# A change to a kernel

A Trainium2 kernel in Tile for eight cores. Each change is traced through the code before it is run; then its result is given, and at the end why.

## The inputs

From the reference program:

~~~python
kernel_name = 'mk_adaln_d1_jaxref_r4_538580'
~~~

The reference program's inputs, by name, type and shape, before any split over the cores:

~~~text
L0_attn_x: bfloat16 [16, 512, 256]
L0_attn_ln1_g: bfloat16 [256]
L0_attn_ln1_b: bfloat16 [256]
L0_attn_ln2_g: bfloat16 [256]
L0_attn_ln2_b: bfloat16 [256]
L0_attn_W_qkv: bfloat16 [256, 768]
L0_attn_W_O: bfloat16 [256, 256]
L0_attn_b_O: bfloat16 [256]
L0_attn_W_ug: bfloat16 [256, 384]
L0_attn_b_ug: bfloat16 [384]
L0_attn_B_w: bfloat16 [256, 128]
L0_attn_A: bfloat16 [128]
L0_attn_C_w: bfloat16 [128, 256]
L0_attn_mlp_W1: bfloat16 [256, 1024]
L0_attn_mlp_b1: bfloat16 [1024]
L0_attn_mlp_W2: bfloat16 [1024, 256]
L0_attn_mlp_b2: bfloat16 [256]
L0_ffn_gate_w: bfloat16 [256, 8]
L0_ffn_dense_1_w: bfloat16 [8, 1024, 256]
L0_ffn_dense_1_b: bfloat16 [8, 1024]
L0_ffn_dense_2_w: bfloat16 [8, 256, 512]
L0_ffn_dense_2_b: bfloat16 [8, 256]
L0_c: bfloat16 [16, 256]
L0_wmod: bfloat16 [256, 1536]
~~~

## The kernel

This version passes the check below.

~~~python
import contextlib
import concourse.bass as bass
from concourse import mybir
from concourse.libnrt import (
    PhysicalAddress, TRN2_NUM_CORES_PER_NODE, get_dma_mask_from_physical, logical_to_physical_core_id)
AX = ("core_a", "core_b", "hbm")
ACT = mybir.ActivationFunctionType
ALU = mybir.AluOpType
XX = mybir.AxisListType.X
BF = mybir.dt.bfloat16
F32 = mybir.dt.float32
I32 = mybir.dt.int32
U32 = mybir.dt.uint32
D = 256
NT = 8
CAP = 384
G1 = 128
G2 = CAP - G1
ROWS = 1024
PW = 130
NEG = -1.0e30
NP = 4
EPS = 1e-5
def input_shard_spec():
    return {"L0_attn_x": (AX, None, None), "L0_c": (AX, None)}
def kernel(tc, ins, outs):
    nc = tc.nc
    P = lambda n: ins["L0_attn_" + n]
    Q = lambda n: ins["L0_ffn_" + n]
    x, out = P("x"), outs[0]
    pid = nc.sync.partition_id()
    dsp = nc.dram_tensor("dispatch_rows", [8 * ROWS, PW], I32)
    yrt = nc.dram_tensor("returned_rows", [2 * 1024, D], BF)
    with (
        tc.sbuf_pool(name="const", bufs=1) as cp,
        tc.sbuf_pool(name="big", bufs=1) as bp,
        contextlib.ExitStack() as phs,
        tc.psum_pool(name="pssc", bufs=3) as pssc,
        tc.psum_pool(name="pssm", bufs=2) as pssm,
    ):
        def sc_tile(n=1024, dt=F32):
            return pssc.tile([128, n], dt, name="sc")
        def sm_tile(n=512, dt=F32):
            return pssm.tile([128, n], dt, name="sm")
        p1 = phs.enter_context(tc.sbuf_pool(name="ph1", bufs=1))
        wp = phs.enter_context(tc.sbuf_pool(name="work1", bufs=2))
        p0 = contextlib.ExitStack()
        pz = p0.enter_context(tc.sbuf_pool(name="ph0", bufs=1))
        xs = p1.tile([128, NT, D], BF, name="xs")
        rowc = cp.tile([4, 128], BF, name="rowc")
        rowa = cp.tile([4, 128], BF, name="rowa")
        mhalf = cp.tile([128, 8], F32, name="mhalf")
        nc.gpsimd.memset(mhalf[:], -0.5)
        ident = cp.tile([128, 128], BF, name="ident")
        nc.vector.memset(ident[:], 0.0)
        nc.gpsimd.affine_select(out=ident[:], in_=ident[:], compare_op=ALU.not_equal, fill=1.0, base=0,
                                pattern=[[-1, 128]], channel_multiplier=1)
        warm = cp.tile([128, 8], F32, name="warm")
        nc.scalar.activation(out=warm[:], in_=mhalf[:], func=ACT.Tanh)
        rowb = cp.tile([14, 128], BF, name="rowb")
        def load_row(eng, dst, r, ap, n):
            eng.dma_start(out=dst[r:r + n, :], in_=ap)
        load_row(nc.sync, rowc, 0, ins["L0_c"].rearrange("b (k p) -> (b k) p", p=128), 4)
        nc.sync.dma_start(out=xs[:, 0:4, :], in_=x[0].rearrange("(t p) d -> p t d", p=128))
        wmod = pz.tile([128, 2, 1536], BF, name="wmod")
        wmv = ins["L0_wmod"].rearrange("(k p) n -> p k n", p=128)
        nc.scalar.dma_start(out=wmod[:, :, 0:512], in_=wmv[:, :, 0:512])
        wqkv = p1.tile([128, 2, 768], BF, name="wqkv")
        nc.scalar.dma_start(out=wqkv[:], in_=P("W_qkv").rearrange("(k p) n -> p k n", p=128))
        load_row(nc.sync, rowa, 0, P("ln1_g").rearrange("(k p) -> k p", p=128), 2)
        load_row(nc.sync, rowa, 2, P("ln1_b").rearrange("(k p) -> k p", p=128), 2)
        nc.sync.dma_start(out=xs[:, 4:8, :], in_=x[1].rearrange("(t p) d -> p t d", p=128))
        rowloads = [(0, P("ln2_g"), 2), (2, P("ln2_b"), 2), (4, P("b_ug")[0:128], 1), (5, P("A"), 1), (6, P("mlp_b1"), 8)]
        for r, ap, n in rowloads:
            load_row(nc.sync, rowb, r, ap.rearrange("(k p) -> k p", p=128), n)
        i_c, i_g1, i_b1 = 0, 4, 6
        i_g2, i_b2, i_bu, i_A, i_m1 = 8, 10, 12, 13, 14
        bw = p1.tile([128, 2, 128], BF, name="bw")
        nc.sync.dma_start(out=bw[:], in_=P("B_w").rearrange("(k p) n -> p k n", p=128))
        wug = p1.tile([128, 2, 384], BF, name="wug")
        nc.sync.dma_start(out=wug[:], in_=P("W_ug").rearrange("(k p) n -> p k n", p=128))
        nc.sync.dma_start(out=wmod[:, :, 512:1536], in_=wmv[:, :, 512:1536])
        w1m = p1.tile([128, 2, 1024], BF, name="w1m")
        nc.sync.dma_start(out=w1m[:], in_=P("mlp_W1").rearrange("(k p) n -> p k n", p=128))
        w2m = p1.tile([128, 8, D], BF, name="w2m")
        nc.sync.dma_start(out=w2m[:], in_=P("mlp_W2").rearrange("(k p) n -> p k n", p=128))
        wo = p1.tile([128, 2, D], BF, name="wo")
        nc.sync.dma_start(out=wo[:], in_=P("W_O").rearrange("(k p) n -> p k n", p=128))
        cw = p1.tile([128, D], BF, name="cw")
        nc.sync.dma_start(out=cw[:], in_=P("C_w")[:, :])
        rb = p1.tile([128, 3, D], BF, name="rb")
        nc.vector.memset(rb[:], 0.0)
        nc.sync.dma_start(out=rb[0:1, 1, :], in_=P("b_ug")[128:384].rearrange("(a n) -> a n", a=1))
        nc.sync.dma_start(out=rb[0:1, 0, :], in_=P("b_O").rearrange("(a n) -> a n", a=1))
        nc.sync.dma_start(out=rb[0:1, 2, :], in_=P("mlp_b2").rearrange("(a n) -> a n", a=1))
        gw = cp.tile([128, 2, 8], BF, name="gw")
        nc.sync.dma_start(out=gw[:], in_=Q("gate_w").rearrange("(k p) n -> p k n", p=128))
        b2r = cp.tile([128, D], BF, name="b2r")
        nc.vector.memset(b2r[:], 0.0)
        nc.sync.dma_start(out=b2r[0:8, :], in_=Q("dense_2_b")[:, :])
        b1r = cp.tile([128, 1024], BF, name="b1r")
        nc.vector.memset(b1r[:], 0.0)
        nc.sync.dma_start(out=b1r[0:8, :], in_=Q("dense_1_b")[:, :])
        b1n = p1.tile([32, 256], BF, name="b1n")
        nc.sync.dma_start(out=b1n[:], in_=Q("dense_1_b").rearrange("e (c n) -> (e c) n", c=4))
        w1t = [bp.tile([128, 2, 2, 512], BF, name=f"w1t{e}") for e in range(8)]
        w2t = [bp.tile([128, 4, D], BF, name=f"w2t{e}") for e in range(8)]
        for e in range(8):
            v1 = Q("dense_1_w")[e].rearrange("(f two) d -> two f d", two=2)
            for gv in range(2):
                nc.sync.dma_start_transpose(out=w1t[e][:, :, gv, :], in_=v1[gv])
            nc.sync.dma_start_transpose(out=w2t[e][:], in_=Q("dense_2_w")[e])
        xnT = p1.tile([128, 2, 64 + 1024], BF, name="xnT")
        nc.vector.memset(xnT[:, :, 0:64], 0.0)
        wq = p1.tile([128, 2, 2, 4, 4, 32], BF, name="wq")
        nc.gpsimd.memset(wq[:].rearrange("p a b c d e -> p (a b c d e)"), 0.0)
        kone_b = cp.tile([2, 4, 32], BF, name="kone_b")
        nc.vector.memset(kone_b[:], 0.0)
        nc.vector.memset(kone_b[:, :, 16:17], 1.0)
        mq = p1.tile([128, 4, 128], BF, name="mq")
        nc.vector.memset(mq[:], 0.0)
        mk = p1.tile([128, 8, 64], BF, name="mk")
        nc.vector.memset(mk[:], 0.0)
        kT = p1.tile([128, 4, 64 + 1024], BF, name="kT")
        nc.vector.memset(kT[:, :, 0:64], 0.0)
        mts = [p1.tile([128, 4, 4, 32], BF, name=f"mt{i}") for i in range(2)]
        for m in mts:
            nc.vector.memset(m[:].rearrange("p a b c -> p (a b c)"), 0.0)
        va = p1.tile([128, 2, 8, 16, 17], BF, name="va")
        nc.vector.memset(va[:, :, :, :, 16:17], 1.0)
        ones = cp.tile([128, 128], BF, name="ones")
        nc.vector.memset(ones[:], 1.0)
        vec = cp.tile([128, 22], F32, name="vec")
        tps = sm_tile(1024, BF)
        nc.tensor.transpose(tps[:, 0:4], rowc[:], ident[0:4, 0:4])
        ch = cp.tile([128, 4], F32, name="ch")
        nc.scalar.mul(ch[:], tps[:, 0:4], 0.5)
        tpk = sm_tile(1024, BF)
        nc.tensor.transpose(tpk[:, 0:2], kone_b[:].rearrange("p a b -> p (a b)"), ident[0:2, 0:2])
        kone = cp.tile([128, 1], F32, name="kone")
        nc.scalar.copy(kone[:], tpk[:, 0:1])
        th_ = cp.tile([128, 4], F32, name="th_")
        nc.scalar.activation(out=th_[:], in_=ch[:], func=ACT.Tanh)
        scb = pz.tile([128, 2, 4, 128], BF, name="scb")
        for i in range(4):
            nc.scalar.activation(out=scb[:, 0, i, :], in_=th_[:, i:i + 1].broadcast_to([128, 128]), func=ACT.Identity,
                                 scale=ch[:, i:i + 1], bias=ch[:, i:i + 1])
        mod0 = pz.tile([128, 2, 2 * D], F32, name="mod0")
        mod = p1.tile([128, 2, 3 * D], F32, name="mod")
        def modulate(b, n):
            pm = sm_tile()
            i = 0
            for hl in range(2 if n else 1):
                for k in range(2):
                    nc.tensor.matmul(pm[:], scb[:, hl, 2 * b + k, :], wmod[:, k, n * 512:(n + 1) * 512], start=(i == 0), stop=(i == (3 if n else 1)))
                    i += 1
            return pm
        def clamp_gate(dst, src):
            ab = wp.tile([128, D], F32, name="fa", bufs=4)
            nc.scalar.activation(out=ab[:], in_=src, func=ACT.Abs)
            nc.scalar.copy(dst, src)
            nc.gpsimd.tensor_scalar(out=dst, in0=dst, scalar1=0.0, scalar2=2.0, op0=ALU.is_ge, op1=ALU.mult)
            nc.gpsimd.tensor_scalar(out=dst, in0=dst, scalar1=-1.0, scalar2=None, op0=ALU.add)
            nc.gpsimd.tensor_scalar(out=ab[:], in0=ab[:], scalar1=0.25, scalar2=None, op0=ALU.max)
            nc.gpsimd.tensor_tensor(out=dst, in0=dst, in1=ab[:], op=ALU.mult)
        sa, ca = [mod0[:, :, i * D:(i + 1) * D] for i in range(2)]
        ga, sb, cb = [mod[:, :, i * D:(i + 1) * D] for i in range(3)]
        for b in range(2):
            pm = modulate(b, 0)
            nc.scalar.activation(out=ca[:, b, :], in_=pm[:, 256:512], func=ACT.Copy, bias=1.0)
            nc.scalar.copy(sa[:, b, :], pm[:, 0:256])
        tpa = sm_tile(1024, BF)
        nc.tensor.transpose(tpa[:, 0:4], rowa[:], ident[0:4, 0:4])
        nc.vector.tensor_copy(vec[:, 4:8], tpa[:, 0:4])
        pows = []
        def ln_stats(src, n):
            st = wp.tile([128, n, 6], F32, name="st")
            mv = wp.tile([128, n, 2], F32, name="mv", bufs=4)
            rstd = wp.tile([128, n], F32, name="rstd", bufs=4)
            for i in range(n):
                nc.vector.bn_stats(out=st[:, i, :], in_=src(i))
                nc.vector.bn_aggr(out=mv[:, i, :], in_=st[:, i, :])
            nc.vector.tensor_scalar(out=rstd[:], in0=mv[:, :, 1], scalar1=EPS, scalar2=None, op0=ALU.add)
            pows.append(nc.gpsimd.tensor_tensor(out=rstd[:], in0=rstd[:], in1=mhalf[:, 0:n], op=ALU.pow))
            return mv[:, :, 0], rstd
        def ada(out_, src, mean, rstd, scale, shift):
            t_ = wp.tile([128, D], F32, name="fa", bufs=4)
            nc.vector.scalar_tensor_tensor(out=t_[:], in0=src, scalar=mean, in1=scale, op0=ALU.subtract, op1=ALU.mult)
            nc.vector.scalar_tensor_tensor(out=out_, in0=t_[:], scalar=rstd, in1=shift, op0=ALU.mult, op1=ALU.add)
        hbf = p1.tile([128, NT, D], BF, name="hbf")
        qT = p1.tile([128, 4, 1024], BF, name="qT")
        stT = p1.tile([128, 1024], BF, name="stT")
        oT = p1.tile([128, 2, 1024], BF, name="oT")
        xo = bp.tile([128, NT, D], F32, name="xo")
        x1 = xo
        h2T = p1.tile([128, 2, 1024], BF, name="h2T")
        lg = cp.tile([128, NT, 8], F32, name="lg")
        mall = cp.tile([128, NT, 8], BF, name="mall")
        gbk = cp.tile([128, 2, D], F32, name="gbk")
        scatters = []
        ln1 = []
        def front_ln(b):
            t0 = 4 * b
            first_ = [ln_stats(lambda i: xs[:, t0 + 2 * hf + i, :], 2) for hf in range(2)]
            tp = [sm_tile(1024, BF) for _ in range(2)]
            second_ = []
            for hf in range(2):
                mean, rstd = first_[hf]
                for i in range(2):
                    ada(hbf[:, t0 + 2 * hf + i, :], xs[:, t0 + 2 * hf + i, :], mean[:, i:i + 1], rstd[:, i:i + 1], ca[:, b, :], sa[:, b, :])
                second_.append(ln_stats(lambda q: hbf[:, t0 + 2 * hf + q, :], 2))
            for i in range(4):
                mean, rstd = second_[i // 2]
                xh1 = wp.tile([128, D], BF, name="xb", bufs=3)
                nc.vector.tensor_scalar(out=xh1[:], in0=hbf[:, t0 + i, :], scalar1=mean[:, i % 2:i % 2 + 1], scalar2=rstd[:, i % 2:i % 2 + 1], op0=ALU.subtract, op1=ALU.mult)
                for k in range(2):
                    nc.tensor.transpose(tp[k][:, i * 128:(i + 1) * 128], xh1[:, k * 128:(k + 1) * 128], ident[:])
            c0 = 64 + 512 * b
            for k in range(2):
                if b == 0 and k:
                    nc.vector.tensor_scalar(out=xnT[:, k, c0:c0 + 512], in0=tp[k][:, 0:512], scalar1=vec[:, i_g1 + k:i_g1 + k + 1],
                                            scalar2=vec[:, i_b1 + k:i_b1 + k + 1], op0=ALU.mult, op1=ALU.add)
                else:
                    nc.scalar.activation(out=xnT[:, k, c0:c0 + 512], in_=tp[k][:, 0:512], func=ACT.Identity,
                                         scale=vec[:, i_g1 + k:i_g1 + k + 1], bias=vec[:, i_b1 + k:i_b1 + k + 1])
        front_ln(0)
        for qk in range(2):
            for k in range(2):
                nc.gpsimd.tensor_copy(
                    wq[:, qk, k, :, :, 0:16],
                    wqkv[:, k, qk * 256:(qk + 1) * 256].rearrange("p (g j d) -> p g j d", g=4, j=4))
        for hf in range(2):
            r = mq[64 * hf:64 * hf + 64]
            nc.gpsimd.affine_select(out=r, in_=r, compare_op=ALU.is_gt, fill=NEG, base=0,
                                    pattern=[[0, 4], [1, 128]], channel_multiplier=-1)
            nc.gpsimd.affine_select(out=r, in_=r, compare_op=ALU.is_ge, fill=NEG, base=64,
                                    pattern=[[0, 4], [-1, 128]], channel_multiplier=1)
        nc.gpsimd.memset(mq[0:64, 0, 0:64], NEG)
        with tc.issue_after(pows[3].ins):
            nc.gpsimd.affine_select(out=mk[:], in_=mk[:], compare_op=ALU.is_gt, fill=NEG, base=0,
                                    pattern=[[0, 8], [-1, 64]], channel_multiplier=1)
            nc.gpsimd.affine_select(out=mk[:], in_=mk[:], compare_op=ALU.is_ge, fill=NEG, base=64,
                                    pattern=[[0, 8], [1, 64]], channel_multiplier=-1)
            nc.gpsimd.memset(mk[0:64, 0, :], NEG)
        tpr = sm_tile(1024, BF)
        nc.tensor.transpose(tpr[:, 0:14], rowb[:], ident[0:14, 0:14])
        nc.vector.tensor_copy(vec[:, 8:22], tpr[:, 0:14])
        abc = p1.tile([128, 512], F32, name="abc")
        with tc.issue_after(pows[3].ins):
            nc.gpsimd.tensor_copy(abc[:], vec[:, i_A:i_A + 1].broadcast_to([128, 512]))
        def front_qk(b, gs):
            c0 = 512 * b
            rhs = lambda k: xnT[:, k, 64 + c0:64 + c0 + 512]
            for g in gs:
                pq = sc_tile()
                for qk in range(2):
                    for k in range(2):
                        nc.tensor.matmul(pq[:, 512 * qk:512 * qk + 512], wq[:, qk, k, g].rearrange("p a b -> p (a b)"), rhs(k), start=(k == 0), stop=(k == 1))
                nc.scalar.mul(qT[:, g, c0:c0 + 512], pq[:, 0:512], 0.25)
                nc.scalar.activation(out=kT[:, g, 64 + c0:64 + c0 + 512], in_=pq[:, 512:1024], func=ACT.Identity, bias=kone[:], scale=1.0)
        def front_v(b):
            c0 = 512 * b
            for par in range(2):
                pvv = sc_tile()
                for s in range(4):
                    a = c0 + 128 * s + 64 * par
                    for k in range(2):
                        nc.tensor.matmul(pvv[:, 256 * s:256 * s + 256], xnT[:, k, a:a + 128], wqkv[:, k, 512:768], start=(k == 0), stop=(k == 1))
                nc.scalar.copy(
                    va[:, par, 4 * b:4 * b + 4, :, 0:16], pvv[:].rearrange("p (s h d) -> p s h d", s=4, h=16))
        def front_ssm(b):
            c0 = 512 * b
            rhs = lambda k: xnT[:, k, 64 + c0:64 + c0 + 512]
            pd = sm_tile()
            for k in range(2):
                nc.tensor.matmul(pd[:], bw[:, k, :], rhs(k), start=(k == 0), stop=False)
            for k in range(2):
                nc.tensor.matmul(pd[:], wug[:, k, 0:128], rhs(k), start=False, stop=(k == 1))
            dr = p1.tile([128, 512], F32, name="dr")
            nc.scalar.activation(out=dr[:], in_=pd[:], func=ACT.Identity, bias=vec[:, i_bu:i_bu + 1], scale=1.0)
            nc.vector.tensor_tensor_scan(out=stT[:, c0:c0 + 512], data0=abc[:], data1=dr[:], initial=0.0, op0=ALU.mult, op1=ALU.add)
        osbs = [p1.tile([128, 4, 16, 16], BF, name=f"osb{b}") for b in range(2)]
        def attn_max(b, g, jp):
            c0 = 512 * b
            mt = mts[g % 2]
            ps = sc_tile()
            for jj in range(2):
                nc.tensor.matmul(ps[:, jj * 512:(jj + 1) * 512], ident[:], mq[:].rearrange("p a b -> p (a b)"), start=True, stop=False, skip_group_check=True)
            for w in range(4):
                for half in range(2):
                    for jj in range(2):
                        j = 2 * jp + jj
                        qa = c0 + 128 * w + 64 * half
                        nc.tensor.matmul(
                            ps[64 * half:64 * half + 64, jj * 512 + w * 128: jj * 512 + w * 128 + 128],
                            qT[32 * j:32 * j + 32, g, qa:qa + 64],
                            kT[32 * j:32 * j + 32, g, qa:qa + 128],
                            start=False, stop=(w == 3 and half == 1), skip_group_check=True, tile_position=(32 * j, 64 * half))
            nc.vector.tensor_reduce(out=mt[:, :, 2 * jp:2 * jp + 2, 16].rearrange("p w j -> p j w"),
                                    in_=ps[:].rearrange("p (j w k) -> p j w k", j=2, w=4),
                                    axis=XX, op=ALU.max, negate=True)
        def attn_sub(b, g):
            c0 = 512 * b
            mt = mts[g % 2]
            pt = sm_tile(1024, BF)
            for w in range(4):
                nc.tensor.transpose(pt[:, w * 128:(w + 1) * 128], mt[:, w].rearrange("p a b -> p (a b)"), ident[:])
            nc.vector.tensor_tensor(out=qT[:, g, c0:c0 + 512], in0=qT[:, g, c0:c0 + 512], in1=pt[:, 0:512], op=ALU.add)
        exs, pos = {}, {}
        def attn_exp(b, g, jp):
            c0 = 512 * b
            ps = sc_tile()
            for jj in range(2):
                nc.tensor.matmul(ps[:, jj * 512:(jj + 1) * 512], ident[:], mk[:].rearrange("p a b -> p (a b)"), start=True, stop=False, skip_group_check=True)
            for w in range(8):
                for jj in range(2):
                    j = 2 * jp + jj
                    qa = c0 + 64 * w
                    nc.tensor.matmul(
                        ps[:, jj * 512 + w * 64: jj * 512 + w * 64 + 64],
                        kT[32 * j:32 * j + 32, g, qa:qa + 128],
                        qT[32 * j:32 * j + 32, g, qa:qa + 64],
                        start=False, stop=(w == 7), skip_group_check=True, tile_position=(32 * j, 0))
            ex = exs[jp] = wp.tile([128, 1024], BF, name="ex", bufs=3)
            nc.scalar.activation(out=ex[:], in_=ps[:], func=ACT.Exp)
        def attn_pv(b, g, jp):
            osb = osbs[b]
            if jp == 0:
                pos[0] = sm_tile()
            pov = pos[0][:, 0:272].rearrange("p (w j d) -> p w j d", w=4, j=4)
            for w in range(8):
                for jj in range(2):
                    j = 2 * jp + jj
                    h = 4 * g + j
                    hf = w % 2
                    nc.tensor.matmul(pov[64 * hf:64 * hf + 64, w // 2, j, :],
                                     exs[jp][:, jj * 512 + w * 64: jj * 512 + w * 64 + 64],
                                     va[:, hf, 4 * b + w // 2, h, :], start=True, stop=True, skip_group_check=True, tile_position=(0, 64 * hf))
            if jp == 1:
                rc = wp.tile([128, 4, 4, 1], F32, name="rc")
                nc.vector.reciprocal(rc[:], pov[:, :, :, 16:17])
                nc.vector.tensor_tensor(out=osb[:, :, 4 * g:4 * g + 4, :], in0=pov[:, :, :, 0:16],
                                        in1=rc[:].broadcast_to([128, 4, 4, 16]), op=ALU.mult)
        wo2 = p1.tile([128, 2, 2, D], BF, name="wo2")
        cw2 = p1.tile([128, 2, D], BF, name="cw2")
        bo2 = p1.tile([128, 2, D], BF, name="bo2")
        def prep_mix():
            with tc.issue_after(pows[7].ins):
                prep_mix_()
        def prep_mix_():
            for i in range(2):
                nc.gpsimd.tensor_scalar(out=wo2[:, :, i, :], in0=wo[:], scalar1=0.5, scalar2=None, op0=ALU.mult)
            nc.gpsimd.tensor_scalar(out=cw2[:, 0, :], in0=cw[:], scalar1=-0.5, scalar2=None, op0=ALU.mult)
            nc.gpsimd.tensor_scalar(out=cw2[:, 1, :], in0=cw[:], scalar1=0.5, scalar2=None, op0=ALU.mult)
            for i in range(2):
                nc.gpsimd.tensor_scalar(out=bo2[:, i, :], in0=rb[:, 0, :], scalar1=0.5, scalar2=None, op0=ALU.mult)
            sc_ = cp.tile([128, 4], F32, name="sc_")
            nc.vector.scalar_tensor_tensor(out=sc_[:], in0=th_[:], scalar=1.0, in1=ch[:], op0=ALU.add, op1=ALU.mult)
            nc.vector.tensor_tensor(out=scb[:, 1], in0=sc_[:].unsqueeze(2).broadcast_to([128, 4, 128]), in1=scb[:, 0], op=ALU.subtract)
            for b in range(2):
                pm = modulate(b, 1)
                clamp_gate(ga[:, b, :], pm[:, 0:256])
                nc.scalar.copy(sb[:, b, :], pm[:, 256:512])
                pm = modulate(b, 2)
                clamp_gate(gbk[:, b, :], pm[:, 256:512])
                nc.scalar.copy(cb[:, b, :], pm[:, 0:256])
                nc.gpsimd.tensor_scalar(out=cb[:, b, :], in0=cb[:, b, :], scalar1=1.0, scalar2=None, op0=ALU.add)
        def prep_route():
            with tc.issue_after(pows[7].ins):
                prep_route_()
        def prep_route_():
            pf = p1.tile([128, PW], I32, name="pf")
            nc.vector.memset(pf[:], 0)
            nc.vector.memset(pf[:, 128:129], 1 << 20)
            nc.sync.dma_start(out=dsp[:, :].rearrange("(p r) c -> p r c", p=128),
                              in_=pf[:].unsqueeze(1).broadcast_to([128, 64, PW]))
            nc.gpsimd.affine_select(out=tri[:], in_=ones[:, 0:128], compare_op=ALU.is_gt, fill=0.0, base=0,
                                    pattern=[[1, 128]], channel_multiplier=-1)
            nc.gpsimd.iota(iot8[:], pattern=[[1, 8]], base=0, channel_multiplier=0, allow_small_or_imprecise_dtypes=True)
            nc.gpsimd.iota(bas8[:], pattern=[[ROWS, 8]], base=0, channel_multiplier=0, allow_small_or_imprecise_dtypes=True)
            nc.gpsimd.iota(idv[:], pattern=[[128, NT], [1024, 2]], base=0, channel_multiplier=1)
            nc.gpsimd.affine_select(out=sel[:], in_=ones[:, :].unsqueeze(1).broadcast_to([128, 8, 128]), compare_op=ALU.is_equal, fill=0.0, base=0,
                                    pattern=[[-1, 8], [0, 128]], channel_multiplier=1)
            tpb = sm_tile(1024, BF)
            nc.tensor.transpose(tpb[:, 64:96], b1n[:].rearrange("a (f two) -> a two f", two=2)[:, 1, :], ident[0:32, 0:32])
            nc.vector.tensor_scalar(out=bvp[:].rearrange("p a b -> p (a b)"), in0=tpb[:, 64:96], scalar1=1.0, scalar2=None, op0=ALU.add)
            for b in range(2):
                nc.gpsimd.tensor_copy(xrs[b][:, :, :, 128:129], idv[:, 4 * b:4 * b + 4, :].unsqueeze(3))
        tri = cp.tile([128, 128], BF, name="tri")
        iot8 = cp.tile([128, 8], F32, name="iot8")
        bas8 = cp.tile([128, 8], F32, name="bas8")
        idv = cp.tile([128, NT, 2], I32, name="idv")
        bas = [bas8, cp.tile([128, 8], F32, name="bas1")]
        full = cp.tile([128, 1], I32, name="full")
        sel = cp.tile([128, 8, 128], BF, name="sel")
        bvp = cp.tile([128, 8, 4], F32, name="bvp")
        xrs = [p1.tile([128, 4, 2, PW], I32, name=f"xr{b}") for b in range(2)]
        def mix_o(b):
            c0 = 512 * b
            for k in range(2):
                pt = sm_tile(1024, BF)
                for w in range(4):
                    nc.tensor.transpose(pt[:, w * 128:(w + 1) * 128], osbs[b][:, w, 8 * k:8 * k + 8, :].rearrange("p a b -> p (a b)"), ident[:])
                nc.scalar.copy(oT[:, k, c0:c0 + 512], pt[:, 0:512])
        def mix(b):
            t0, c0 = 4 * b, 512 * b
            for i in range(4):
                tk = c0 + 128 * i
                ps = sc_tile()
                pg, pa = ps[:, 0:256], ps[:, 512:1024]
                for k in range(2):
                    nc.tensor.matmul(pg, xnT[:, k, 64 + tk:64 + tk + 128], wug[:, k, 128:384], start=(k == 0), stop=False)
                nc.tensor.matmul(pg, ones[:], rb[:, 1, :], start=False, stop=True)
                for k in range(2):
                    nc.tensor.matmul(pa, oT[:, k, tk:tk + 128], wo2[:, k].rearrange("p a b -> p (a b)"), start=(k == 0), stop=False, skip_group_check=True)
                nc.tensor.matmul(pa, stT[:, tk:tk + 128], cw2[:].rearrange("p a b -> p (a b)"), start=False, stop=False, skip_group_check=True)
                nc.tensor.matmul(ps[:, 768:1024], ident[:], hbf[:, t0 + i, :], start=False, stop=False, skip_group_check=True)
                nc.tensor.matmul(pa, ones[:], bo2[:].rearrange("p a b -> p (a b)"), start=False, stop=True, skip_group_check=True)
                th = wp.tile([128, D], F32, name="fa", bufs=4)
                nc.scalar.activation(out=th[:], in_=pg, func=ACT.Tanh, scale=0.5)
                nc.vector.tensor_tensor(out=th[:], in0=ps[:, 512:768], in1=th[:], op=ALU.mult)
                nc.vector.tensor_tensor(out=x1[:, t0 + i, :], in0=ps[:, 768:1024], in1=th[:], op=ALU.add)
        def ln2(b):
            t0, c0 = 4 * b, 512 * b
            tp = [sm_tile(1024, BF) for _ in range(2)]
            for i in range(4):
                q = i % 2
                if q == 0:
                    mean, rstd = ln_stats(lambda r: x1[:, t0 + i + r, :], 2)
                    nm2 = wp.tile([128, 1], F32, name="nm2")
                    nc.vector.scalar_tensor_tensor(out=nm2[:], in0=mean[:, 1:2], scalar=-1.0, in1=rstd[:, 1:2], op0=ALU.mult, op1=ALU.mult)
                xh2 = wp.tile([128, D], BF, name="xb", bufs=3)
                if q:
                    nc.scalar.activation(out=xh2[:], in_=x1[:, t0 + i, :], func=ACT.Identity, scale=rstd[:, 1:2], bias=nm2[:])
                else:
                    nc.vector.tensor_scalar(out=xh2[:], in0=x1[:, t0 + i, :], scalar1=mean[:, 0:1], scalar2=rstd[:, 0:1], op0=ALU.subtract, op1=ALU.mult)
                for k in range(2):
                    nc.tensor.transpose(tp[k][:, i * 128:(i + 1) * 128], xh2[:, k * 128:(k + 1) * 128], ident[:])
            for k in range(2):
                nc.vector.tensor_scalar(out=h2T[:, k, c0:c0 + 512], in0=tp[k][:, 0:512],
                                        scalar1=vec[:, i_g2 + k:i_g2 + k + 1], scalar2=vec[:, i_b2 + k:i_b2 + k + 1], op0=ALU.mult, op1=ALU.add)
            for i in range(4):
                nc.gpsimd.tensor_tensor(out=x1[:, t0 + i, :], in0=x1[:, t0 + i, :], in1=ga[:, b, :], op=ALU.mult)
                nc.gpsimd.tensor_tensor(out=x1[:, t0 + i, :], in0=x1[:, t0 + i, :], in1=xs[:, t0 + i, :], op=ALU.add)
        hid = p1.tile([128, 8, 512], BF, name="hid")
        def mlp1(b, cs):
            c0 = 512 * b
            for c2 in cs:
                ph = sc_tile()
                for cc in range(2):
                    c = 2 * c2 + cc
                    for k in range(2):
                        nc.tensor.matmul(ph[:, 512 * cc:512 * cc + 512], w1m[:, k, c * 128:(c + 1) * 128], h2T[:, k, c0:c0 + 512], start=(k == 0), stop=(k == 1))
                for cc in range(2):
                    c = 2 * c2 + cc
                    nc.scalar.activation(out=hid[:, c, :], in_=ph[:, 512 * cc:512 * cc + 512], func=ACT.Gelu, bias=vec[:, i_m1 + c:i_m1 + c + 1], scale=1.0)
        def mlp2(b):
            t0 = 4 * b
            for i2 in range(2):
                pm = sm_tile()
                for ii in range(2):
                    i = 2 * i2 + ii
                    for c in range(8):
                        nc.tensor.matmul(pm[:, 256 * ii:256 * ii + 256], hid[:, c, i * 128:(i + 1) * 128], w2m[:, c, :], start=(c == 0), stop=False)
                    nc.tensor.matmul(pm[:, 256 * ii:256 * ii + 256], ones[:], rb[:, 2, :], start=False, stop=True)
                x2 = wp.tile([128, 2, D], F32, name="x2")
                nc.vector.tensor_tensor(out=x2[:], in0=pm[:].rearrange("p (a d) -> p a d", a=2), in1=ga[:, b, :].unsqueeze(1).broadcast_to([128, 2, D]), op=ALU.mult)
                nc.vector.tensor_tensor(out=xo[:, t0 + 2 * i2:t0 + 2 * i2 + 2, :], in0=x2[:], in1=x1[:, t0 + 2 * i2:t0 + 2 * i2 + 2, :], op=ALU.add)
        def route_h(b):
            t0, xr = 4 * b, xrs[b]
            for hf in range(2):
                mean, rstd = ln_stats(lambda i: xo[:, t0 + 2 * hf + i, :], 2)
                for i in range(2):
                    q = 2 * hf + i
                    ada(xr[:, q, 0, 0:128].bitcast(BF), xo[:, t0 + q, :], mean[:, i:i + 1], rstd[:, i:i + 1], cb[:, b, :], sb[:, b, :])
                    nc.vector.tensor_copy(xr[:, q, 1, 0:128].bitcast(BF), xr[:, q, 0, 0:128].bitcast(BF))
        def route_a(b):
            t0, xr = 4 * b, xrs[b]
            plg = sm_tile()
            for i in range(4):
                pt = sm_tile(1024, BF)
                for k in range(2):
                    nc.tensor.transpose(pt[:, k * 128:(k + 1) * 128], xr[:, i, 0, k * 64:(k + 1) * 64].bitcast(BF), ident[:])
                h3T = wp.tile([128, 2, 128], BF, name="h3T")
                nc.scalar.copy(h3T[:].rearrange("p a b -> p (a b)"), pt[:, 0:256])
                for k in range(2):
                    nc.tensor.matmul(plg[:, i * 8:(i + 1) * 8], h3T[:, k, :], gw[:, k, :], start=(k == 0), stop=(k == 1), skip_group_check=True)
            nc.vector.tensor_copy(lg[:, t0:t0 + 4, :].rearrange("p a b -> p (a b)"), plg[:, 0:32])
        def route_b(b):
            t0, xr = 4 * b, xrs[b]
            mx = wp.tile([128, 4, 8], F32, name="mx")
            ix = wp.tile([128, 4, 8], U32, name="ix")
            for i in range(4):
                nc.vector.max_with_indices(mx[:, i, :], ix[:, i, :], lg[:, t0 + i, :])
            ixf = wp.tile([128, 4, 2, 1], F32, name="ixf")
            nc.vector.tensor_copy(ixf[:], ix[:, :, 0:2].unsqueeze(3))
            oh = wp.tile([128, 4, 2, 8], F32, name="oh")
            nc.vector.tensor_tensor(out=oh[:], in0=iot8[:].unsqueeze(1).unsqueeze(1).broadcast_to([128, 4, 2, 8]),
                                    in1=ixf[:].broadcast_to([128, 4, 2, 8]), op=ALU.is_equal)
            nc.vector.tensor_tensor(out=mall[:, t0:t0 + 4, :], in0=oh[:, :, 0, :], in1=oh[:, :, 1, :], op=ALU.add)
            wt = wp.tile([128, 4, 2], F32, name="wt")
            dl = wp.tile([128, 4], F32, name="dl")
            nc.vector.tensor_tensor(out=dl[:], in0=mx[:, :, 1], in1=mx[:, :, 0], op=ALU.subtract)
            nc.scalar.activation(out=dl[:], in_=dl[:], func=ACT.Exp)
            nc.vector.tensor_scalar(out=wt[:, :, 0], in0=dl[:], scalar1=1.0, scalar2=None, op0=ALU.add)
            nc.vector.reciprocal(wt[:, :, 0], wt[:, :, 0])
            nc.vector.tensor_tensor(out=wt[:, :, 1], in0=dl[:], in1=wt[:, :, 0], op=ALU.mult)
            nc.vector.tensor_copy(xr[:, :, :, 129:130].bitcast(F32), wt[:].unsqueeze(3))
            prk = sm_tile()
            for i in range(4):
                t = t0 + i
                for tt in range(t0, t):
                    nc.tensor.matmul(prk[:, i * 8:(i + 1) * 8], ones[:, 0:128], mall[:, tt, :], start=(tt == t0), stop=False, skip_group_check=True)
                nc.tensor.matmul(prk[:, i * 8:(i + 1) * 8], tri[:], mall[:, t, :], start=(t == t0), stop=True, skip_group_check=True)
            for tt in range(t0, t0 + 4):
                nc.tensor.matmul(prk[:, 32:40], ones[:, 0:128], mall[:, tt, :], start=(tt == t0), stop=(tt == t0 + 3), skip_group_check=True)
            rk = wp.tile([128, 4, 8], F32, name="rk")
            nc.vector.tensor_tensor(out=rk[:], in0=prk[:, 0:32].rearrange("p (a b) -> p a b", a=4),
                                    in1=bas[b][:].unsqueeze(1).broadcast_to([128, 4, 8]), op=ALU.add)
            if b == 0:
                nc.vector.scalar_tensor_tensor(out=bas[1][:], in0=prk[:, 32:40], scalar=float(G1), in1=bas8[:], op0=ALU.max, op1=ALU.add)
            else:
                fl = wp.tile([128, 8], F32, name="fl")
                nc.vector.tensor_tensor(out=fl[:], in0=bas[1][:], in1=bas8[:], op=ALU.subtract)
                nc.vector.tensor_tensor(out=fl[:], in0=prk[:, 32:40], in1=fl[:], op=ALU.add)
                fm = wp.tile([128, 1], F32, name="fm")
                nc.vector.tensor_reduce(out=fm[:], in_=fl[:], axis=XX, op=ALU.max)
                nc.vector.tensor_copy(full[:], fm[:])
            nc.vector.tensor_tensor(out=oh[:], in0=oh[:], in1=rk[:].unsqueeze(2).broadcast_to([128, 4, 2, 8]), op=ALU.mult)
            pf32 = wp.tile([128, 4, 2], F32, name="pf32")
            nc.vector.tensor_reduce(out=pf32[:], in_=oh[:], axis=XX, op=ALU.add)
            pos = wp.tile([128, 4, 2], U32, name="pos")
            nc.vector.tensor_copy(pos[:], pf32[:])
            for i in range(4):
                for kk in range(2):
                    s = nc.gpsimd.indirect_dma_start(
                        out=dsp[:, :], out_offset=bass.IndirectOffsetOnAxis(ap=pos[:, i, kk:kk + 1], axis=0),
                        in_=xr[:, i, kk, :], in_offset=None)
                    for o in scatters:
                        tc.declare_no_dep(s.ins, o.ins, reason="each token and choice has its own row")
                    scatters.append(s)
        returns = []
        def give_back(ys, rows_):
            r = nc.gpsimd.indirect_dma_start(
                out=yrt[:, :], out_offset=bass.IndirectOffsetOnAxis(ap=rows_[:, 128:129].bitcast(U32), axis=0),
                in_=ys, in_offset=None, bounds_check=2047, oob_is_err=False)
            for o in returns:
                tc.declare_no_dep(r.ins, o.ins, reason="each token and choice has its own row")
            returns.append(r)
        b1v = b1r[:].rearrange("a (f two) -> a two f", two=2)
        xe1s, xeT1s, act1s = {}, {}, {}
        def gather1(e):
            xe = xe1s[e] = pg.tile([128, PW], I32, name="xe1", bufs=8)
            nc.sync.dma_start(out=xe[:], in_=dsp[e * ROWS:e * ROWS + G1, :])
        def turn1(e):
            xeT = xeT1s[e] = pg.tile([128, 2, G1], BF, name="xeT1", bufs=2)
            pt = sm_tile(1024, BF)
            for k in range(2):
                nc.tensor.transpose(pt[:, k * 128:(k + 1) * 128], xe1s[e][:, k * 64:(k + 1) * 64].bitcast(BF), ident[:])
            nc.scalar.copy(xeT[:].rearrange("p a b -> p (a b)"), pt[:, 0:256])
        def first1(e):
            xeT = xeT1s[e]
            ps = sc_tile()
            for gv in range(2):
                for c in range(4):
                    o_ = ps[:, 512 * gv + 128 * c:512 * gv + 128 * c + 128]
                    for k in range(2):
                        nc.tensor.matmul(o_, w1t[e][:, k, gv, c * 128:(c + 1) * 128], xeT[:, k, :], start=(k == 0), stop=False, skip_group_check=True)
                    nc.tensor.matmul(o_, b1v[:, gv, c * 128:(c + 1) * 128], sel[:, e, :], start=False, stop=True, skip_group_check=True)
            th = pg.tile([128, 512], F32, name="th1", bufs=1)
            nc.scalar.activation(out=th[:], in_=ps[:, 0:512], func=ACT.Tanh, scale=0.851)
            gs = pg.tile([128, 512], BF, name="gs1", bufs=2)
            nc.vector.tensor_scalar(out=gs[:], in0=ps[:, 0:512], scalar1=9.0, scalar2=0.5, op0=ALU.min, op1=ALU.mult)
            vv = act1s[e] = pg.tile([128, 512], BF, name="vv1", bufs=2)
            nc.vector.tensor_scalar(out=vv[:], in0=ps[:, 512:1024], scalar1=9.0, scalar2=-9.0, op0=ALU.min, op1=ALU.max)
            nc.vector.scalar_tensor_tensor(out=gs[:], in0=th[:], scalar=1.0, in1=gs[:], op0=ALU.add, op1=ALU.mult)
            nc.vector.scalar_tensor_tensor(out=vv[:], in0=vv[:], scalar=1.0, in1=gs[:], op0=ALU.add, op1=ALU.mult)
        def second1(e):
            py = sm_tile()
            for c in range(4):
                nc.tensor.matmul(py[:, 0:256], act1s[e][:, c * 128:(c + 1) * 128], w2t[e][:, c, :], start=(c == 0), stop=False)
            nc.tensor.matmul(py[:, 0:256], sel[:, e, 0:128], b2r[:], start=False, stop=True)
            ys = pg.tile([128, D], BF, name="ys1", bufs=4)
            nc.scalar.activation(out=ys[:], in_=py[:, 0:256], func=ACT.Copy, scale=xe1s[e][:, 129:130].bitcast(F32))
            give_back(ys[:], xe1s[e])
        steps = [(b, g) for b in range(2) for g in range(4)]
        def group1(e):
            first1(e)
            if e + 1 < 8:
                turn1(e + 1)
            if e:
                second1(e - 1)
        mid = {
            1: lambda: (front_ssm(0),),
            4: lambda: (mix_o(0), mix(0)),
        }
        after = {
            0: lambda: (front_ln(1),),
            1: lambda: (prep_mix(),),
            2: lambda: (front_qk(1, (0, 1, 2, 3)),),
            3: lambda: (front_v(1), front_ssm(1), prep_route()),
            4: lambda: (ln2(0),),
            5: lambda: (mlp1(0, (0, 1, 2, 3)), mlp2(0), route_h(0)),
            6: lambda: (route_a(0),),
            7: lambda: (route_b(0),),
        }
        with tc.manual_schedule(engines={mybir.EngineType.PE}):
            front_qk(0, (0,))
            attn_max(0, 0, 0)
            attn_max(0, 0, 1)
            front_qk(0, (1, 2, 3))
            attn_sub(0, 0)
            front_v(0)
            for n, (b, g) in enumerate(steps):
                nxt = steps[n + 1] if n + 1 < 8 else None
                if nxt:
                    attn_max(*nxt, 0)
                attn_exp(b, g, 0)
                if nxt:
                    attn_max(*nxt, 1)
                attn_exp(b, g, 1)
                if n in mid:
                    mid[n]()
                attn_pv(b, g, 0)
                if nxt:
                    attn_sub(*nxt)
                attn_pv(b, g, 1)
                if n in after:
                    after[n]()
            p0.close()
            pg = phs.enter_context(tc.sbuf_pool(name="first", bufs=1, reuse_waits="tile"))
            mix_o(1)
            for e in range(8):
                gather1(e)
            mix(1)
            turn1(0)
            ln2(1)
            group1(0)
            mlp1(1, range(4))
            mlp2(1)
            route_h(1)
            group1(1)
            group1(2)
            group1(3)
            route_a(1)
            group1(4)
            route_b(1)
            for e in range(5, 8):
                group1(e)
            second1(7)
        phs.close()
        p2 = phs.enter_context(tc.sbuf_pool(name="ph2", bufs=1, reuse_waits="tile"))
        wp = phs.enter_context(tc.sbuf_pool(name="work2", bufs=3, reuse_waits="tile"))
        xes, xeTs, acts = {}, {}, {}
        def gather(e):
            xe = xes[e] = wp.tile([128, 2, PW], I32, name="xe", bufs=4)
            nc.sync.dma_start(out=xe[:], in_=dsp[e * ROWS + G1:e * ROWS + CAP, :].rearrange("(s p) c -> p s c", p=128))
        def turn(e):
            xeT = xeTs[e] = wp.tile([128, 2, G2], BF, name="xeT")
            pt = sm_tile(1024, BF)
            for k in range(2):
                for s in range(2):
                    nc.tensor.transpose(pt[:, G2 * k + s * 128:G2 * k + (s + 1) * 128], xes[e][:, s, k * 64:(k + 1) * 64].bitcast(BF), ident[:])
            nc.scalar.copy(xeT[:], pt[:, 0:2 * G2].rearrange("p (k n) -> p k n", k=2))
            acts[e] = wp.tile([128, 4, G2], BF, name="act")
        def first(e, h):
            xeT, act = xeTs[e], acts[e]
            ps = sc_tile()
            pg_, pv_ = ps[:, 0:512], ps[:, 512:1024]
            for cc in range(2):
                c = 2 * h + cc
                o_ = pg_[:, G2 * cc:G2 * cc + G2]
                for k in range(2):
                    nc.tensor.matmul(o_, w1t[e][:, k, 0, c * 128:(c + 1) * 128], xeT[:, k, :], start=(k == 0), stop=False, skip_group_check=True)
                nc.tensor.matmul(o_, b1v[:, 0, c * 128:(c + 1) * 128], sel[:, e, :].unsqueeze(1).broadcast_to([128, 2, 128]), start=False, stop=True, skip_group_check=True)
            for cc in range(2):
                c = 2 * h + cc
                o_ = pv_[:, G2 * cc:G2 * cc + G2]
                for k in range(2):
                    nc.tensor.matmul(o_, w1t[e][:, k, 1, c * 128:(c + 1) * 128], xeT[:, k, :], start=(k == 0), stop=(k == 1), skip_group_check=True)
            sg = wp.tile([128, 512], BF, name="sg")
            nc.scalar.activation(out=sg[:], in_=pg_, func=ACT.Sigmoid, scale=1.702)
            vv = wp.tile([128, 512], BF, name="vv")
            for cc in range(2):
                nc.scalar.activation(out=vv[:, G2 * cc:G2 * cc + G2], in_=pv_[:, G2 * cc:G2 * cc + G2], func=ACT.Identity, bias=bvp[:, e, 2 * h + cc:2 * h + cc + 1], scale=1.0)
            gs = wp.tile([128, 512], BF, name="gs")
            nc.vector.scalar_tensor_tensor(out=gs[:], in0=pg_, scalar=9.0, in1=sg[:], op0=ALU.min, op1=ALU.mult)
            nc.vector.tensor_scalar(out=vv[:], in0=vv[:], scalar1=10.0, scalar2=-8.0, op0=ALU.min, op1=ALU.max)
            nc.vector.tensor_tensor(out=act[:, 2 * h:2 * h + 2, :].rearrange("p a b -> p (a b)"), in0=gs[:], in1=vv[:], op=ALU.mult)
        def second(e, s):
            xe, act = xes[e], acts[e]
            py = sm_tile()
            for c in range(4):
                nc.tensor.matmul(py[:, 0:256], act[:, c, s * 128:(s + 1) * 128], w2t[e][:, c, :], start=(c == 0), stop=False)
            nc.tensor.matmul(py[:, 0:256], sel[:, e, 0:128], b2r[:], start=False, stop=True)
            ys = wp.tile([128, D], BF, name="ys", bufs=8)
            wt_ = xe[:, s, 129:130].bitcast(F32)
            nc.vector.tensor_scalar(out=ys[:], in0=py[:, 0:256], scalar1=wt_, scalar2=None, op0=ALU.mult)
            give_back(ys[:], xe[:, s, :])
        for e in range(3):
            gather(e)
        with tc.manual_schedule(engines={mybir.EngineType.PE}):
            turn(0)
            turn(1)
            first(0, 0)
            first(0, 1)
            for e in range(8):
                if e + 3 < 8:
                    gather(e + 3)
                nxt = e + 1 < 8
                if nxt:
                    first(e + 1, 0)
                second(e, 0)
                if nxt:
                    first(e + 1, 1)
                second(e, 1)
                if e + 2 < 8:
                    turn(e + 2)
                if e == 5:
                    fullest = nc.values_load(full[0:1, 0:1], min_val=0, max_val=ROWS)
        def rest(e, r):
            xe = wp.tile([128, PW], I32, name="xe", bufs=4)
            nc.sync.dma_start(out=xe[:], in_=dsp[e * ROWS + r:e * ROWS + r + 128, :])
            pt = sm_tile(1024, BF)
            for k in range(2):
                nc.tensor.transpose(pt[:, k * 128:(k + 1) * 128], xe[:, k * 64:(k + 1) * 64].bitcast(BF), ident[:])
            xeT = wp.tile([128, 2, 128], BF, name="xeT")
            nc.scalar.copy(xeT[:].rearrange("p a b -> p (a b)"), pt[:, 0:256])
            ps = sc_tile()
            for gv in range(2):
                for c in range(4):
                    o_ = ps[:, 512 * gv + 128 * c:512 * gv + 128 * c + 128]
                    for k in range(2):
                        nc.tensor.matmul(o_, w1t[e][:, k, gv, c * 128:(c + 1) * 128], xeT[:, k, :], start=(k == 0), stop=False, skip_group_check=True)
                    nc.tensor.matmul(o_, b1v[:, gv, c * 128:(c + 1) * 128], sel[:, e, :], start=False, stop=True, skip_group_check=True)
            sg = wp.tile([128, 512], BF, name="sg")
            nc.scalar.activation(out=sg[:], in_=ps[:, 0:512], func=ACT.Sigmoid, scale=1.702)
            gs = wp.tile([128, 512], BF, name="gs")
            nc.vector.scalar_tensor_tensor(out=gs[:], in0=ps[:, 0:512], scalar=9.0, in1=sg[:], op0=ALU.min, op1=ALU.mult)
            vv = wp.tile([128, 512], BF, name="vv")
            nc.vector.tensor_scalar(out=vv[:], in0=ps[:, 512:1024], scalar1=9.0, scalar2=-9.0, op0=ALU.min, op1=ALU.max)
            act = wp.tile([128, 512], BF, name="act")
            nc.vector.scalar_tensor_tensor(out=act[:], in0=vv[:], scalar=1.0, in1=gs[:], op0=ALU.add, op1=ALU.mult)
            py = sm_tile()
            for c in range(4):
                nc.tensor.matmul(py[:, 0:256], act[:, c * 128:(c + 1) * 128], w2t[e][:, c, :], start=(c == 0), stop=False)
            nc.tensor.matmul(py[:, 0:256], sel[:, e, 0:128], b2r[:], start=False, stop=True)
            ys = wp.tile([128, D], BF, name="ys", bufs=8)
            nc.vector.tensor_scalar(out=ys[:], in0=py[:, 0:256], scalar1=xe[:, 128 + 1:130].bitcast(F32), scalar2=None, op0=ALU.mult)
            give_back(ys[:], xe)
        with tc.If(fullest > CAP):
            for e in range(8):
                for r in range(CAP, ROWS, 128):
                    rest(e, r)
        fins = [p2.tile([128, 2, D], BF, name=f"fin{k}") for k in range(NP)]
        evs = [p2.tile([128, 8, 2, D], BF, name=f"every{k}") for k in range(NP)]
        yv = yrt[:, :].rearrange("(k t p) d -> k p t d", k=2, p=128)
        for k in range(NP):
            y2 = p2.tile([128, 2, 2, D], BF, name=f"y2{k}")
            for kk in range(2):
                nc.sync.dma_start(out=y2[:, kk], in_=yv[kk][:, 2 * k:2 * k + 2, :])
            a = p2.tile([128, 2, D], F32, name=f"fa{k}")
            nc.vector.tensor_tensor(out=a[:], in0=y2[:, 0], in1=y2[:, 1], op=ALU.add)
            nc.vector.tensor_tensor(out=a[:], in0=a[:], in1=gbk[:, k // 2, :].unsqueeze(1).broadcast_to([128, 2, D]), op=ALU.mult)
            nc.vector.tensor_tensor(out=fins[k][:], in0=a[:], in1=xo[:, 2 * k:2 * k + 2, :], op=ALU.add)
        phys = lambda lg, arm: logical_to_physical_core_id(lg, arm.node_id_4, trn_type="TRN2")
        with tc.collective(replica_groups=[list(range(8))], shared_outs=[e[:] for e in evs], sems=NP) as cc:
            for k in range(NP):
                for arm in tc.SwitchCoreId([mybir.EngineType.Pool], n=4 * TRN2_NUM_CORES_PER_NODE):
                    rank = arm.logical % 8
                    first = arm.logical - rank
                    dst = phys(first, arm)
                    pa = PhysicalAddress.from_phys(dst)
                    cc.remote_dma(evs[k][:, rank], fins[k][:], remote_sem=cc.sems[k], pid=pa.pnc, routing_id=pa.rid,
                                  dma_engine_mask=get_dma_mask_from_physical(arm.pa.phys, dst))
                    if rank == 0:
                        arrivals = sum(bin(get_dma_mask_from_physical(phys(first + r, arm), dst)).count("1") for r in range(8))
                        cc.wait_inc(cc.sems[k], arrivals, acquire=[evs[k][:]])
        with tc.If(pid == 0):
            for k in range(NP):
                for t in range(2 * k, 2 * k + 2):
                    nc.sync.dma_start(out=out.rearrange("(r b) (t p) d -> t b p r d", p=128, r=8)[t % 4, t // 4],
                                      in_=evs[k][:, :, t % 2, :])
~~~

## The check

Each version is built for the chip and then run in the instruction-level simulator with its race detector on. The run must end, and the outputs must be finite and agree with the reference within bounds. A version can fail by a data race, a semaphore race, a deadlock, NaN or inf, wrong values, a read of memory that it has not written, or a refusal by the build. The simulator fills memory that was never written with NaN and refuses most reads of bytes that still belong to an earlier tile. Tile gives a tile its slot at its first write; tiles of one tag take their slots in the order in which the code first writes them, while other ready work may be reordered; a deadlock over slots is found when the kernel is built.

## Change 1, to the kernel above

~~~diff
--- before.py
+++ after.py
@@ -473,7 +473,7 @@
                 for i in range(2):
                     q = 2 * hf + i
                     ada(xr[:, q, 0, 0:128].bitcast(BF), xo[:, t0 + q, :], mean[:, i:i + 1], rstd[:, i:i + 1], cb[:, b, :], sb[:, b, :])
-                    nc.vector.tensor_copy(xr[:, q, 1, 0:128].bitcast(BF), xr[:, q, 0, 0:128].bitcast(BF))
+                    nc.scalar.copy(xr[:, q, 1, 0:128].bitcast(BF), xr[:, q, 0, 0:128].bitcast(BF))
         def route_a(b):
             t0, xr = 4 * b, xrs[b]
             plg = sm_tile()
@@ -567,14 +567,16 @@
                     for k in range(2):
                         nc.tensor.matmul(o_, w1t[e][:, k, gv, c * 128:(c + 1) * 128], xeT[:, k, :], start=(k == 0), stop=False, skip_group_check=True)
                     nc.tensor.matmul(o_, b1v[:, gv, c * 128:(c + 1) * 128], sel[:, e, :], start=False, stop=True, skip_group_check=True)
-            th = pg.tile([128, 512], F32, name="th1", bufs=1)
-            nc.scalar.activation(out=th[:], in_=ps[:, 0:512], func=ACT.Tanh, scale=0.851)
+            sg = pg.tile([128, 512], BF, name="sg1", bufs=2)
+            nc.scalar.activation(out=sg[:], in_=ps[:, 0:512], func=ACT.Tanh, scale=0.851)
+            vv = pg.tile([128, 512], BF, name="vv1", bufs=2)
+            nc.scalar.activation(out=vv[:], in_=ps[:, 512:1024], func=ACT.Copy, bias=1.0)
+            nc.scalar.activation(out=sg[:], in_=sg[:], func=ACT.Copy, scale=0.5, bias=0.5)
             gs = pg.tile([128, 512], BF, name="gs1", bufs=2)
-            nc.vector.tensor_scalar(out=gs[:], in0=ps[:, 0:512], scalar1=9.0, scalar2=0.5, op0=ALU.min, op1=ALU.mult)
-            vv = act1s[e] = pg.tile([128, 512], BF, name="vv1", bufs=2)
-            nc.vector.tensor_scalar(out=vv[:], in0=ps[:, 512:1024], scalar1=9.0, scalar2=-9.0, op0=ALU.min, op1=ALU.max)
-            nc.vector.scalar_tensor_tensor(out=gs[:], in0=th[:], scalar=1.0, in1=gs[:], op0=ALU.add, op1=ALU.mult)
-            nc.vector.scalar_tensor_tensor(out=vv[:], in0=vv[:], scalar=1.0, in1=gs[:], op0=ALU.add, op1=ALU.mult)
+            nc.vector.scalar_tensor_tensor(out=gs[:], in0=ps[:, 0:512], scalar=9.0, in1=sg[:], op0=ALU.min, op1=ALU.mult)
+            nc.vector.tensor_scalar(out=vv[:], in0=vv[:], scalar1=10.0, scalar2=-8.0, op0=ALU.min, op1=ALU.max)
+            ac = act1s[e] = pg.tile([128, 512], BF, name="ac1", bufs=2)
+            nc.vector.tensor_tensor(out=ac[:], in0=vv[:], in1=gs[:], op=ALU.mult)
         def second1(e):
             py = sm_tile()
             for c in range(4):
@@ -593,6 +595,8 @@
         mid = {
             1: lambda: (front_ssm(0),),
             4: lambda: (mix_o(0), mix(0)),
+            6: lambda: (route_h(0),),
+            7: lambda: (route_a(0),),
         }
         after = {
             0: lambda: (front_ln(1),),
@@ -600,8 +604,7 @@
             2: lambda: (front_qk(1, (0, 1, 2, 3)),),
             3: lambda: (front_v(1), front_ssm(1), prep_route()),
             4: lambda: (ln2(0),),
-            5: lambda: (mlp1(0, (0, 1, 2, 3)), mlp2(0), route_h(0)),
-            6: lambda: (route_a(0),),
+            5: lambda: (mlp1(0, (0, 1, 2, 3)), mlp2(0)),
             7: lambda: (route_b(0),),
         }
         with tc.manual_schedule(engines={mybir.EngineType.PE}):
@@ -633,19 +636,22 @@
             for e in range(8):
                 gather1(e)
             mix(1)
+            ln2(1)
+            mlp1(1, (0, 1))
             turn1(0)
-            ln2(1)
-            group1(0)
-            mlp1(1, range(4))
+            first1(0)
+            mlp1(1, (2, 3))
+            turn1(1)
             mlp2(1)
             route_h(1)
+            second1(0)
             group1(1)
-            group1(2)
-            group1(3)
+            first1(2)
             route_a(1)
-            group1(4)
+            turn1(3)
+            second1(1)
             route_b(1)
-            for e in range(5, 8):
+            for e in range(3, 8):
                 group1(e)
             second1(7)
         phs.close()
@@ -710,12 +716,12 @@
                 nxt = e + 1 < 8
                 if nxt:
                     first(e + 1, 0)
+                if e + 2 < 8:
+                    turn(e + 2)
                 second(e, 0)
                 if nxt:
                     first(e + 1, 1)
                 second(e, 1)
-                if e + 2 < 8:
-                    turn(e + 2)
                 if e == 5:
                     fullest = nc.values_load(full[0:1, 0:1], min_val=0, max_val=ROWS)
         def rest(e, r):
~~~

### Trace

1. The hunks, in order.
 - `route_h`: the copy of choice 0's row into choice 1's row of `xr` moves from `nc.vector` to `nc.scalar`.
 - `first1`: tag `th1` (F32, 1 buffer) goes. Tags `sg1` and `ac1` (BF, 2 buffers each) arrive. `vv1` now holds v+1, and `act1s[e]` names the `ac1` tile.
 - `mid`/`after`: `route_h(0)` moves from the end of step 5 to the middle of step 6, and `route_a(0)` from the end of step 6 to the middle of step 7.
 - Tail of the first phase: the order of `ln2(1)`, `mlp1(1)`, `turn1`, `first1`, `second1` and `group1` calls is rewritten.
 - Second phase: `turn(e + 2)` moves ahead of `second(e, 0)`.

2. `route_h`. Both operands are `.bitcast(BF)` views of 128 I32 words, so 256 bf16 values in SBUF, legal for ScalarE. `ada` writes choice 0 on VectorE and Tile's tile tracking orders the copy after it. Columns 128 and 129 are untouched. This closes.

3. `first1`, values. `sg` = tanh(0.851 g), then 0.5·sg + 0.5, which is sigmoid(1.702 g). `gs` = min(g, 9)·sg, as before apart from bf16 rounding. `vv` = v+1 clamped to [-8, 10], which equals clamp(v, ±9)+1. The product goes to `ac`. The second phase uses the same formula with `scalar1=10.0, scalar2=-8.0`. Each VectorE instruction has at most one PSUM tensor input: `ps[:, 0:512]` with `sg`, then SBUF only. Values hold.

4. Space. Is the growth of `first` affordable? Bytes per partition, 32-byte padded:
 - `first`: xe1 8·544 = 4352, xeT1 1024, sg1 2048, vv1 2048, gs1 2048, ac1 2048, ys1 2048, sum 15616.
 - `big`: 32768 + 16384 + 8192 = 57344.
 - `ph1`: about 108960, with kT and va 8704 each, xr 8320, qT and hid 8192 each.
 - `const`: about 9472.
 - `work1`: about 19200, with ex 6144, fa and x2 4096 each.

 The total is about 210592. The Trainium skill gives about 208 KiB usable on trn2 once the descriptor scratch is taken out, that is 212992. `ph0` is closed by `p0.close()` before. About 2400 bytes remain, so the sum fits, narrowly.

5. `mid[6]` and `mid[7]`. `mlp2(0)` at the end of step 5 is traced before `route_h(0)`, so `xo[:, 0:4]` is written first. `route_a(0)` at step 7 takes `sm` tiles: `plg` keeps one slot and each `pt` uses the other. Does another `sm` tile stay live there? `pos[0] = sm_tile()` is made only in `attn_pv(b, g, 0)`, after `mid[n]()`, and step 6's tile was read out at its `jp == 1`. No live tile is left, so PE does not block itself. `route_b(0)` still follows, with `lg[:, 0:4]` written.

6. Tail order by hand, with `group1(e)` unchanged as `first1(e)`, `turn1(e + 1)`, and `if e: second1(e - 1)`:
 - mix(1), ln2(1), mlp1(1, (0, 1)), turn1(0), first1(0), mlp1(1, (2, 3)), turn1(1), mlp2(1), route_h(1);
 - second1(0);
 - group1(1): first1(1), turn1(2), second1(0);
 - first1(2), route_a(1), turn1(3), second1(1), route_b(1);
 - group1(3): first1(3), turn1(4), second1(2), and so on to group1(7): first1(7), second1(6);
 - second1(7).

 Experts 1 to 7 are each finished once. Expert 0 is finished twice: by the explicit line and again inside `group1(1)`.

7. Slots in that order. `xeT1` (2): tiles 0, 1, then 2 after first1(0) has read 0, then 3 after first1(1). `ac1` (2): 0, 1, and tile 2 first written in first1(2), after the second second1(0) in trace order; tile 3 comes after second1(1). `hid` keeps columns 0 to 3 between the two `mlp1` calls, and `mlp2(1)` comes after both. There is no stale read and no cycle. `ys1` (4): the first pass of expert 0 takes one slot and the repeat takes the next, so slot reuse does not link the two; only from the fifth `ys` on must a tile await an earlier DMA.

8. What does the repeat write? `second1(0)` ends in `give_back(ys[:], xe1s[0])`, an indirect DMA to `yrt` at the row indices in `xe1s[0][:, 128:129]`. `xe1s[0]` is unchanged between the passes, so both DMAs address exactly the same rows, up to 128 of them; unused rows hold 1<<20 and fall outside `bounds_check=2047`. The bytes are the same too, since `act1s[0]` still names the same tile. The final values are therefore right whichever lands last.

9. Are the two DMAs ordered? Tile would order two writers of `yrt`, but `give_back` runs `for o in returns: tc.declare_no_dep(r.ins, o.ins, reason="each token and choice has its own row")`. The first DMA is in `returns` when the second is made, so the edge is removed, and its stated reason is now false for this pair. The repeat waits for its own `ys`, which comes from fresh matmuls and an activation. None of these waits for the first DMA: `xe1s[0]` and `act1s[0]` are only read. Both are issued from GpSimd. Does one queue order them? The Trainium skill states that a later descriptor's completion does not guarantee that an earlier one has finished writing, and that only the completion semaphore orders DMAs. No printed line waits on the first semaphore between the two. The later read into `y2` awaits both, which does not separate the two writes.

10. Second phase. `turn(e + 2)` before `second(e, 0)`: `xe` (4) holds e to e+3; `xeT` (3) holds e to e+2; `act` (3) gets its first write in `first(e + 2, 0)`, one trip later. For e = 0, `turn(2)` reads `xes[2]`, gathered before the loop; for e = 5, `turn(7)` reads `xes[7]`, gathered at e = 4. `pt` is a short-lived `sm` tile. Nothing opens here.

11. Weighing. Values, slots, bytes and PE order hold. The one fault is the second `second1(0)`: two unordered writes to the same `yrt` rows, on every schedule, with Tile's edge switched off by `declare_no_dep`. The data agree, so no wrong number would show; a race detector working on actual rows would report it. The doubt is whether the detector treats writes by indirect DMAs from one queue as ordered, or honours the declaration. The forecast is a data race on `yrt`.

Verdict before the run: it fails with a data race (chance of passing: 36 in 100).

### Result

The version failed with a data race.

~~~text
concourse.bass_interp.WorkerRaceCondition: Worker process crashed during simulation: 1 (exit code 1), 2 (exit code 1), 3 (exit code 1), 4 (exit code 1), 5 (exit code 1), 6 (exit code 1), 7 (exit code 1), 8 (exit code 1)
Worker 1 raised bass_rust.RaceCondition: Single-core race (core 0)
WRITE(returned_rows) without proper synchronization with prior op WRITE(returned_rows) that updates DMASW0_88 to 32, but this WRITE only waited on DMASW0_88 >= 16. Both are SDMA packets (numbered per (queue, engine) ring, over the whole run, in the order their producers registered them): prior is packet #8 on SWDGE queue 0 (qPoolDynamic) engine 0; current is packet #9 on SWDGE queue 0 (qPoolDynamic) engine 0: same ring (engine 0), but no packet from #8 up to (not including) #9 carries DMB or WB, and a bit on the later packet itself orders nothing before it. Remedy: DMB or WB on the earlier pac [cut]
Prior Instruction I-2252 :  PL DMACopy wait:S[Activation_88]>=112 out=[dt.bfloat16@returned_rows_set:[[256, 2048], [1, 256]]] in=[dt.bfloat16@ys1_2248_set:[[256, 128], [1, 256]], dt.uint32@xe1_1973_set+128:[[130, 128], [1, 1]], R[Pool_val_2047_2250]] queue=qPoolDynamic mode=Copy oob_is_err=False cce_op=AluOpType.bypass single_packet=False ant_dge_precooked=False  update:S[DMASW0_88]+=16 layer=timed_kernel
Current Instruction I-2303 :  PL DMACopy wait:S[Activation_88]>=119 out=[dt.bfloat16@returned_rows_set:[[256, 2048], [1, 256]]] in=[dt.bfloat16@ys1_2299_set:[[256, 128], [1, 256]], dt.uint32@xe1_1973_set+128:[[130, 128], [1, 1]], R[Pool_val_2047_2301]] queue=qPoolDynamic mode=Copy oob_is_err=False cce_op=AluOpType.bypass single_packet=False ant_dge_precooked=False  update:S[DMASW1_88]+=16 layer=timed_kernel
~~~

## Trying a fix

Steps 6, 8 and 9 found this fault. Prior I-2252 reads `ys1_2248`, current I-2303 reads `ys1_2299`. Both take rows from `xe1_1973`; packets #8 and #9 share engine 0's ring. The message is cut after its remedy begins. Expert 0 needs one return; `group1(1)` supplies it.

~~~diff
--- before.py
+++ after.py
@@ -645,5 +645,4 @@
             mlp2(1)
             route_h(1)
-            second1(0)
             group1(1)
             first1(2)
~~~

Without the explicit line, experts 0 to 7 each reach `second1` once, so every first-phase return has its own rows and the `declare_no_dep` reason holds again. `ac1` and `xeT1` still hold at most two live tiles, and no bytes are added. The remaining risk lies in the second phase, which the stopped run may not have finished, and in the bf16 sigmoid of `first1`. Chance of passing: 88 in 100.

The patched version passed the check.

The run confirms that one `second1(0)`, the call inside `group1(1)`, is enough, and that no second fault lay behind the race in the simulator; the patched version was not run on a chip. The patch cures the fault and adds no ordering. It gives up the early place of `second1(0)`: expert 0 now returns after `first1(1)` and `turn1(2)`. No run tested the other hunks alone.

## Why change 1 failed

The deciding rule is that a later write in one ring is not ordered after an earlier write. It comes from the message and from the Trainium skill's page on DMA, where only the completion semaphore orders two DMAs. Before the change `group1(0)` to `group1(7)` and the closing `second1(7)` finished each expert once, so the reason given to `declare_no_dep` was true of these returns.

On a chip the writes would be unordered too, but both carry the same bytes to the same rows, since `act1s[0]` and `xe1s[0]` do not change between them, and the reads into `y2` come later. Likely only the checker objects (not run).

The trace in hindsight. Steps 6, 8 and 9 decided it, and they hold. The first result settles step 11's doubt: the detector treats the two writes from one queue as unordered, and the declaration does not excuse them. That the build reached the simulator settles step 4's question whether the total fits. The pass of the patched version bears out the values of step 3 within the check's bounds, and the slots and order of steps 5 and 10.

To carry over. When a call order is unrolled by hand around a helper that itself calls a stage, count how often each index is finished, and recheck every `declare_no_dep` whose reason assumes that each is written once.
